# A change to a kernel

A Trainium2 kernel in Tile for eight cores. Each change is traced through the code before it is run; then its result is given, and at the end why.

## The inputs

From the reference program:

~~~python
kernel_name = 'mk_perceiver_d1_seqx_r4_88d1f6'
~~~

The reference program's inputs, by name, type and shape, before any split over the cores:

~~~text
x: bfloat16 [64, 64, 256]
ctx_1024: bfloat16 [64, 256, 256]
L0_xattn_Wq: bfloat16 [256, 1024]
L0_xattn_Wkv: bfloat16 [256, 2048]
L0_xattn_Wo: bfloat16 [1024, 256]
L0_xattn_bo: bfloat16 [256]
L0_attn_Wq: bfloat16 [256, 256]
L0_attn_Wk: bfloat16 [256, 256]
L0_attn_Wv: bfloat16 [256, 256]
L0_attn_ln_gamma: bfloat16 [256]
L0_attn_ln_beta: bfloat16 [256]
L0_ffn_w1: bfloat16 [1024, 256]
L0_ffn_conv_w: bfloat16 [1024, 1, 3]
L0_ffn_conv_b: bfloat16 [1024]
L0_ffn_w2: bfloat16 [256, 1024]
~~~

## The kernel

This version passes the check below.

~~~python
from concourse import bass, mybir
F32 = mybir.dt.float32
BF = mybir.dt.bfloat16
I32 = mybir.dt.int32
ALU = mybir.AluOpType
ACTF = mybir.ActivationFunctionType
AX = mybir.AxisListType
MAGIC = 12582912.0
def input_shard_spec():
    s = ("core_a", "core_b", "hbm")
    return {"x": (s, None, None), "ctx_1024": (s, None, None)}
class Kern:
    def __init__(self, tc, ins, outs):
        self.tc, self.nc, self.ins, self.outs = tc, tc.nc, ins, outs
    def load_weights(self):
        nc, ins, w = self.nc, self.ins, self.wp
        t = {}
        xs, cxs = [], []
        xv = ins["x"][:, :, :].rearrange("b t d -> (b t) d")
        cv = ins["ctx_1024"][:, :, :].rearrange("b (c p) d -> p (b c) d", p=128)
        def pair(i):
            x = w.tile([128, 256], BF, name="x%d" % i)
            nc.sync.dma_start(x[:], xv[i * 128:(i + 1) * 128, :])
            cx = w.tile([128, 4, 256], BF, name="cx%d" % i)
            nc.sync.dma_start(cx[:], cv[:, i * 4:(i + 1) * 4, :])
            xs.append(x)
            cxs.append(cx)
        def mat(nm, src, pat, shape, **kw):
            t[nm] = w.tile(shape, BF, name=nm)
            nc.sync.dma_start(t[nm][:], src.rearrange(pat, p=128))
        pair(0)
        mat("wq", ins["L0_xattn_Wq"][:, :], "(c p) n -> p c n", [128, 2, 1024])
        wkv = ins["L0_xattn_Wkv"][:, :]
        mat("wk", wkv[:, 0:1024], "(c p) n -> p c n", [128, 2, 1024])
        mat("wv", wkv[:, 1024:2048], "(c p) n -> p c n", [128, 2, 1024])
        pair(1)
        mat("wo", ins["L0_xattn_Wo"][:, :], "(j p) n -> p j n", [128, 8, 256])
        for k in ("Wq", "Wk", "Wv"):
            mat("a" + k, ins["L0_attn_" + k][:, :], "(c p) n -> p c n", [128, 2, 256])
        mat("w1", ins["L0_ffn_w1"][:, :], "(j p) n -> p j n", [128, 8, 256])
        for nm, key in (("bo", "L0_xattn_bo"), ("gam", "L0_attn_ln_gamma"), ("bet", "L0_attn_ln_beta")):
            t[nm] = w.tile([128, 256], BF, name=nm)
            nc.sync.dma_start(t[nm][:], ins[key][:].rearrange("(o n) -> o n", o=1).broadcast_to((128, 256)))
        t["cw"] = w.tile([128, 1024, 3], BF, name="cw")
        nc.sync.dma_start(t["cw"][:].rearrange("p c k -> p (c k)"),
                          ins["L0_ffn_conv_w"][:, 0, :].rearrange("(o c) k -> o (c k)", o=1).broadcast_to((128, 3072)))
        self.cbz = w.tile([128, 1024], BF, name="cbz")
        nc.gpsimd.memset(self.cbz[:], 0.0)
        nc.sync.dma_start(self.cbz[0:1, :], ins["L0_ffn_conv_b"][:].rearrange("(o n) -> o n", o=1))
        mat("w2", ins["L0_ffn_w2"][:, :], "(c p) n -> p c n", [128, 2, 1024])
        pair(2)
        pair(3)
        self.t, self.xs, self.cxs = t, xs, cxs
    def consts(self):
        nc, w = self.nc, self.wp
        self.idf = w.tile([128, 128], F32, name="idf")
        nc.gpsimd.memset(self.idf[:], 1.0)
        nc.gpsimd.affine_select(out=self.idf[:], in_=self.idf[:], pattern=[[-1, 128]], base=0,
                                channel_multiplier=1, compare_op=ALU.is_equal, fill=0.0)
        self.idb = w.tile([128, 128], BF, name="idb")
        nc.vector.tensor_copy(self.idb[:], self.idf[:])
        self.ones = w.tile([128, 128], F32, name="ones")
        nc.vector.memset(self.ones[:], 1.0)
        self.halfb = w.tile([128, 128], BF, name="halfb")
        nc.vector.memset(self.halfb[:], 0.5)
        self.mhalf = w.tile([128, 1], F32, name="mhalf")
        nc.vector.memset(self.mhalf[:], -0.5)
        io = w.tile([128, 64], I32, name="io")
        d0 = w.tile([128, 64], F32, name="d0")
        d1 = w.tile([128, 64], F32, name="d1")
        self.dist = w.tile([128, 64], F32, name="dist")
        for b in range(2):
            sl = slice(64 * b, 64 * b + 64)
            nc.gpsimd.iota(io[sl, :], pattern=[[1, 64]], base=0, channel_multiplier=-1)
        nc.vector.tensor_copy(d0[:], io[:])
        nc.vector.tensor_scalar(out=d1[:], in0=d0[:], scalar1=-1.0, scalar2=None, op0=ALU.mult)
        nc.vector.tensor_tensor(out=d0[:], in0=d0[:], in1=d1[:], op=ALU.max)
        nc.vector.tensor_scalar(out=self.dist[:], in0=d0[:], scalar1=1.0 / 1024.0, scalar2=None, op0=ALU.mult)
    def tern_scale(self, src, name):
        nc, w = self.nc, self.wp
        s = w.tile([128, 1], F32, name=name + "_s")
        junk = self.bg.tile([128, 2048], BF, name="junk", tag="PT")
        nc.scalar.activation(out=junk[:], in_=src, func=ACTF.Abs, accum_out=s[:])
        ps = self.bank("n")
        nc.tensor.matmul(ps[:, 0:1], self.ones[:], s[:], start=True, stop=True)
        m = w.tile([128, 1], F32, name=name + "_m")
        nc.vector.tensor_scalar(out=m[:], in0=ps[:, 0:1], scalar1=1.0 / 262144.0, scalar2=1e-5, op0=ALU.mult, op1=ALU.max)
        hp = w.tile([128, 1], F32, name=name + "_hp")
        hn = w.tile([128, 1], F32, name=name + "_hn")
        nc.vector.tensor_scalar(out=hp[:], in0=m[:], scalar1=0.5, scalar2=None, op0=ALU.mult)
        nc.vector.tensor_scalar(out=hn[:], in0=m[:], scalar1=-0.5, scalar2=None, op0=ALU.mult)
        return m, hp, hn
    def ternary(self, src, hp, hn, name, shape):
        nc = self.nc
        a = self.bg.tile(shape, BF, name=name + "_a", tag="th", bufs=3)
        nc.vector.tensor_scalar(out=a[:], in0=src[:], scalar1=hn[:], scalar2=None, op0=ALU.is_lt)
        o = self.bg.tile(shape, BF, name=name + "_t", tag="th", bufs=3)
        nc.vector.tensor_scalar(out=o[:], in0=src[:], scalar1=hp[:], scalar2=None, op0=ALU.is_gt)
        nc.vector.tensor_tensor(out=o[:], in0=o[:], in1=a[:], op=ALU.subtract)
        return o
    def tr(self, out, in_):
        self.nc.tensor.transpose(out, in_, self.idb[:])
    def prep_x(self):
        nc, w, t = self.nc, self.wp, self.t
        self.wkT = w.tile([128, 8, 256], BF, name="wkT")
        for half in range(2):
            ps = self.bank("n", BF)
            for jj in range(4):
                for c in range(2):
                    j = half * 4 + jj
                    self.tr(ps[:, jj * 256 + c * 128: jj * 256 + c * 128 + 128], t["wk"][:, c, j * 128:(j + 1) * 128])
            nc.vector.tensor_copy(self.wkT[:, half * 4:half * 4 + 4, :], ps[:].rearrange("p (j n) -> p j n", j=4))
    def prep_rest(self):
        nc, w, t = self.nc, self.wp, self.t
        self.aT = {}
        for k in ("Wq", "Wk", "Wv"):
            o = w.tile([128, 2, 256], BF, name="T" + k)
            ps = self.bank("a", BF)
            for ic in range(2):
                for oc in range(2):
                    self.tr(ps[:, ic * 256 + oc * 128: ic * 256 + oc * 128 + 128], t["a" + k][:, oc, ic * 128:(ic + 1) * 128])
            nc.vector.tensor_copy(o[:], ps[:, 0:512].rearrange("p (j n) -> p j n", j=2))
            self.aT[k] = o
        yield
        self.m1, hp, hn = self.tern_scale(t["w1"][:].rearrange("p j n -> p (j n)"), "w1s")
        T1 = self.ternary(t["w1"], hp, hn, "w1q", [128, 8, 256])
        yield
        cwc = self.bg.tile([128, 3, 1024], BF, name="cwc", tag="PT")
        nc.scalar.activation(out=cwc[:], in_=t["cw"][:].rearrange("p c k -> p k c"), func=ACTF.Copy, scale=0.5)
        self.w1T = w.tile([128, 3, 2, 1024], BF, name="w1T")
        t1T = self.bg.tile([128, 2, 1024], BF, name="t1T", tag="th", bufs=3)
        for c in range(2):
            ps = self.bank("n", BF)
            for j in range(8):
                self.tr(ps[:, j * 128:(j + 1) * 128], T1[:, j, c * 128:(c + 1) * 128])
            nc.vector.tensor_copy(t1T[:, c], ps[:])
        for k in range(3):
            for c in range(2):
                nc.vector.tensor_tensor(out=self.w1T[:, k, c], in0=t1T[:, c], in1=cwc[:, k], op=ALU.mult)
        yield
        self.m2, hp, hn = self.tern_scale(t["w2"][:].rearrange("p j n -> p (j n)"), "w2s")
        T2 = self.ternary(t["w2"], hp, hn, "w2q", [128, 2, 1024])
        yield
        self.w2T = w.tile([128, 8, 256], BF, name="w2T")
        for half in range(2):
            ps = self.bank("n", BF)
            for jj in range(4):
                for c in range(2):
                    j = half * 4 + jj
                    self.tr(ps[:, jj * 256 + c * 128: jj * 256 + c * 128 + 128], T2[:, c, j * 128:(j + 1) * 128])
            nc.vector.tensor_copy(self.w2T[:, half * 4:half * 4 + 4, :], ps[:].rearrange("p (j n) -> p j n", j=4))
        yield
    def rstd(self, var, tag):
        nc, s = self.nc, self.sm
        rs = s.tile([128, 1], F32, name=tag + "rs")
        ve = s.tile([128, 1], F32, name=tag + "ve")
        nc.vector.tensor_scalar(out=ve[:], in0=var, scalar1=1e-5, scalar2=None, op0=ALU.add)
        nc.gpsimd.tensor_tensor(out=rs[:], in0=ve[:], in1=self.mhalf[:], op=ALU.pow)
        return rs
    def stats(self, src, tag):
        nc, s = self.nc, self.sm
        st = s.tile([128, 6], F32, name=tag + "st")
        nc.vector.bn_stats(out=st[:], in_=src)
        ag = s.tile([128, 2], F32, name=tag + "ag")
        nc.vector.bn_aggr(out=ag[:], in_=st[:])
        return ag
    def ln(self, src, out, tag):
        nc, s = self.nc, self.sm
        st = s.tile([128, 6], F32, name=tag + "st")
        nc.vector.bn_stats(out=st[:], in_=src)
        ag = s.tile([128, 2], F32, name=tag + "ag")
        nc.vector.bn_aggr(out=ag[:], in_=st[:])
        rs = self.rstd(ag[:, 1:2], tag)
        nc.vector.tensor_scalar(out=out, in0=src, scalar1=ag[:, 0:1], scalar2=rs[:], op0=ALU.subtract, op1=ALU.mult)
    def bank(self, tag, dt=F32):
        return self.ps.tile([128, 512] if dt == F32 else [128, 1024], dt, name="ps" + tag, tag=tag, bufs=self.banks[tag])
    def front(self, i, d):
        nc, s, b, t = self.nc, self.sm, self.bg, self.t
        x, cx = self.xs[i], self.cxs[i]
        xn = b.tile([128, 256], BF, name="xn")
        self.ln(x[:], xn[:], "l1")
        cxT = d["cxT"] = b.tile([128, 2, 512], BF, name="cxT")
        pc = self.bank("f", BF)
        for c in range(2):
            for k in range(4):
                self.tr(pc[:, c * 512 + k * 128: c * 512 + (k + 1) * 128], cx[:, k, c * 128:(c + 1) * 128])
        nc.vector.tensor_copy(cxT[:], pc[:].rearrange("p (c n) -> p c n", c=2))
        yield
        xnT = self.trans2(xn, "xnT", "f")
        yield
        qT = b.tile([128, 8, 128], BF, name="qT")
        for hh in range(2):
            ps = self.bank("f")
            for j in range(hh * 4, hh * 4 + 4):
                for c in range(2):
                    nc.tensor.matmul(ps[:, (j % 4) * 128:(j % 4 + 1) * 128], t["wq"][:, c, j * 128:(j + 1) * 128], xnT[:, c, :], start=(c == 0), stop=(c == 1))
            nc.scalar.copy(qT[:, hh * 4:hh * 4 + 4], ps[:].rearrange("p (j n) -> p j n", j=4))
            yield
        qp = d["qp"] = b.tile([128, 2, 2, 8, 2, 64], BF, name="qp")
        for hh in range(2):
            for c in range(2):
                pp = [self.bank("f") for _ in range(2)]
                for j in range(4):
                    for par in range(2):
                        jj = hh * 4 + j
                        nc.tensor.matmul(pp[par][:, j * 128:(j + 1) * 128], self.wkT[par * 64:par * 64 + 64, jj, c * 128:(c + 1) * 128],
                                         qT[par * 64:par * 64 + 64, jj, :], start=True, stop=True)
                for par in range(2):
                    nc.scalar.copy(qp[:, c, hh, par * 4:par * 4 + 4].rearrange("p a b q -> p (a b q)"), pp[par][:])
                yield
        V = d["V"] = b.tile([128, 4, 16, 65], BF, name="V")
        nc.gpsimd.memset(V[:, :, :, 64:65], 1.0)
        for k in range(4):
            for n in range(2):
                ps = self.bank("f")
                for c in range(2):
                    nc.tensor.matmul(ps[:], cxT[:, c, k * 128:(k + 1) * 128], t["wv"][:, c, n * 512:(n + 1) * 512], start=(c == 0), stop=(c == 1))
                nc.scalar.copy(V[:, k, n * 8:n * 8 + 8, 0:64], ps[:].rearrange("p (h d) -> p h d", h=8))
                yield
    def back(self, i, d):
        nc, s, b, t = self.nc, self.sm, self.bg, self.t
        cxT, qp, V, x = d["cxT"], d["qp"], d["V"], self.xs[i]
        xb = b.tile([128, 256], F32, name="xb")
        nc.gpsimd.tensor_tensor(out=xb[:], in0=x[:], in1=t["bo"][:], op=ALU.add)
        PT = b.tile([128, 4, 2, 8, 64], BF, name="PT")
        o = b.tile([128, 16, 64], BF, name="o")
        for hh in range(2):
            for k in range(4):
                ps = self.bank("b")
                for c in range(2):
                    nc.tensor.matmul(ps[:], cxT[:, c, k * 128:(k + 1) * 128], qp[:, c, hh, :, k // 2, :], start=(c == 0), stop=(c == 1))
                nc.scalar.activation(out=PT[:, k, hh].rearrange("p a q -> p (a q)"), in_=ps[:], func=ACTF.Exp, scale=0.125)
                yield
            for g in range(2):
                po = self.bank("b")
                for hl in range(4):
                    h = hh * 8 + g * 4 + hl
                    for bb in range(2):
                        for kc in range(2):
                            nc.tensor.matmul(po[bb * 64:bb * 64 + 64, hl * 65:hl * 65 + 65], PT[:, bb * 2 + kc, hh, (h % 2) * 4 + (h % 8) // 2, :],
                                             V[:, bb * 2 + kc, h, :], start=(kc == 0), stop=(kc == 1))
                pv = po[:, 0:260].rearrange("p (h e) -> p h e", h=4)
                h0 = hh * 8 + g * 4
                r = self.sums[:, i, h0:h0 + 4]
                nc.vector.reciprocal(out=r, in_=pv[:, :, 64])
                nc.vector.tensor_tensor(out=o[:, h0:h0 + 4, :], in0=pv[:, :, 0:64],
                                        in1=r.rearrange("p (h o) -> p h o", o=1).broadcast_to((128, 4, 64)), op=ALU.mult)
                yield
        oT = b.tile([128, 8, 128], BF, name="oT")
        pp = self.bank("b", BF)
        of = o[:].rearrange("p h d -> p (h d)")
        for j in range(8):
            self.tr(pp[:, j * 128:(j + 1) * 128], of[:, j * 128:(j + 1) * 128])
        nc.vector.tensor_copy(oT[:].rearrange("p j n -> p (j n)"), pp[:])
        yield
        pw = self.bank("b")
        for j in range(8):
            nc.tensor.matmul(pw[:, 0:256], oT[:, j], t["wo"][:, j], start=(j == 0), stop=(j == 7))
        x1 = b.tile([128, 256], F32, name="x1")
        nc.vector.tensor_tensor(out=x1[:], in0=pw[:, 0:256], in1=xb[:], op=ALU.add)
        d["x1"] = x1
        yield
    def trans2(self, src, name, tag):
        nc = self.nc
        o = self.bg.tile([128, 2, 128], BF, name=name)
        pp = self.bank(tag, BF)
        for c in range(2):
            self.tr(pp[:, c * 128:(c + 1) * 128], src[:, c * 128:(c + 1) * 128])
        nc.vector.tensor_copy(o[:], pp[:, 0:256].rearrange("p (c n) -> p c n", c=2))
        return o
    def attn(self, i, x1, out):
        nc, s, b, t = self.nc, self.sm, self.bg, self.t
        y = b.tile([128, 256], BF, name="y")
        self.ln(x1[:], y[:], "l2")
        xb = b.tile([128, 256], F32, name="x1b", tag="xb")
        nc.gpsimd.tensor_tensor(out=xb[:], in0=x1[:], in1=t["bet"][:], op=ALU.add)
        yield
        yT = self.trans2(y, "yT", "a")
        yield
        pq = self.bank("a")[:].rearrange("p (a n) -> p a n", a=4)
        for w, k in enumerate(("Wq", "Wk")):
            for ec in range(2):
                for c in range(2):
                    nc.tensor.matmul(pq[:, w * 2 + ec], self.aT[k][:, c, ec * 128:(ec + 1) * 128], yT[:, c], start=(c == 0), stop=(c == 1))
        k2 = b.tile([128, 2, 128], BF, name="k2")
        nc.scalar.copy(k2[:], pq[:, 2:4])
        q2 = b.tile([128, 2, 2, 2, 64], BF, name="q2")
        for par in range(2):
            nc.vector.tensor_scalar(out=q2[:, :, :, par, :], in0=pq[:, 0:2].rearrange("p c (b k) -> p c b k", b=2),
                                    scalar1=self.pmask[:, par:par + 1], scalar2=None, op0=ALU.mult)
        pv = self.bank("a")
        for c in range(2):
            nc.tensor.matmul(pv[:, 0:256], yT[:, c], self.aT["Wv"][:, c, :], start=(c == 0), stop=(c == 1))
        v2 = b.tile([128, 16, 17], BF, name="v2")
        nc.gpsimd.memset(v2[:, :, 16:17], 1.0)
        nc.scalar.copy(v2[:, :, 0:16], pv[:, 0:256].rearrange("p (h d) -> p h d", h=16))
        yield
        S = b.tile([128, 4, 4, 64], F32, name="S", tag="th", bufs=3)
        for i4 in range(4):
            pb = self.bank("a")
            for ec in range(2):
                for bb in range(2):
                    nc.tensor.matmul(pb[bb * 64:bb * 64 + 64, ec * 128:(ec + 1) * 128], k2[i4 * 32:i4 * 32 + 32, ec, bb * 64:bb * 64 + 64],
                                     q2[i4 * 32:i4 * 32 + 32, ec, bb].rearrange("p r k -> p (r k)"), start=True, stop=True,
                                     tile_position=(i4 * 32, bb * 64))
            nc.vector.tensor_tensor(out=S[:, i4], in0=pb[:, 0:256].rearrange("p (e k) -> p e k", e=4),
                                    in1=self.dist[:].rearrange("p (o k) -> p o k", o=1).broadcast_to((128, 4, 64)), op=ALU.mult)
        yield
        P = b.tile([128, 4, 4, 64], BF, name="P2")
        nc.scalar.activation(out=P[:].rearrange("p a b q -> p (a b q)"), in_=S[:].rearrange("p a b q -> p (a b q)"), func=ACTF.Exp)
        yield
        po = self.bank("a")
        for h in range(16):
            ec, i4, par = h // 8, (h % 8) // 2, h % 2
            for bb in range(2):
                bs = slice(bb * 64, bb * 64 + 64)
                nc.tensor.matmul(po[bs, h * 17:(h + 1) * 17], P[bs, i4, ec * 2 + par, :], v2[bs, h, :], start=True, stop=True,
                                 tile_position=(bb * 64, bb * 64))
        pov = po[:, 0:272].rearrange("p (h e) -> p h e", h=16)
        r = self.sums[:, i, 16:32]
        nc.vector.reciprocal(out=r, in_=pov[:, :, 16])
        ao = b.tile([128, 16, 16], F32, name="ao")
        nc.vector.tensor_tensor(out=ao[:], in0=pov[:, :, 0:16], in1=r.rearrange("p (h o) -> p h o", o=1).broadcast_to((128, 16, 16)), op=ALU.mult)
        yield
        af = ao[:].rearrange("p h d -> p (h d)")
        ag = self.stats(af, "l3")
        rs = self.rstd(ag[:, 1:2], "l3")
        nc.vector.scalar_tensor_tensor(out=af, in0=af, scalar=ag[:, 0:1], in1=t["gam"][:], op0=ALU.subtract, op1=ALU.mult)
        x2 = b.tile([128, 256], F32, name="x2")
        nc.vector.scalar_tensor_tensor(out=x2[:], in0=af, scalar=rs[:], in1=xb[:], op0=ALU.mult, op1=ALU.add)
        out.append(x2)
        yield
    def ffn(self, x2, res):
        nc, s, b, t = self.nc, self.sm, self.bg, self.t
        ag = self.stats(x2[:], "l4")
        rs = self.rstd(ag[:, 1:2], "l4")
        z = b.tile([128, 256], F32, name="z")
        nc.vector.tensor_scalar(out=z[:], in0=x2[:], scalar1=ag[:, 0:1], scalar2=None, op0=ALU.subtract)
        am = s.tile([128, 1], F32, name="am")
        nc.vector.tensor_reduce(out=am[:], in_=z[:], axis=AX.X, op=ALU.max, apply_absolute_value=True)
        nc.vector.tensor_scalar(out=am[:], in0=am[:], scalar1=rs[:], scalar2=1e-5, op0=ALU.mult, op1=ALU.max)
        sc = s.tile([128, 1], F32, name="sc")
        nc.vector.reciprocal(out=sc[:], in_=am[:])
        nc.vector.tensor_scalar(out=sc[:], in0=sc[:], scalar1=rs[:], scalar2=127.0, op0=ALU.mult, op1=ALU.mult)
        dq = s.tile([128, 1], F32, name="dq")
        nc.vector.tensor_scalar(out=dq[:], in0=am[:], scalar1=self.m1[:], scalar2=1.0 / 127.0, op0=ALU.mult, op1=ALU.mult)
        nc.vector.tensor_scalar(out=z[:], in0=z[:], scalar1=sc[:], scalar2=MAGIC, op0=ALU.mult, op1=ALU.add)
        zq = b.tile([128, 256], BF, name="zq")
        nc.vector.tensor_scalar(out=zq[:], in0=z[:], scalar1=MAGIC, scalar2=dq[:], op0=ALU.subtract, op1=ALU.mult)
        zT = b.tile([128, 3, 2, 2, 64], BF, name="zT")
        nc.gpsimd.memset(zT[:], 0.0)
        yield
        pp = self.bank("n", BF)
        for c in range(2):
            self.tr(pp[:, c * 128:(c + 1) * 128], zq[:, c * 128:(c + 1) * 128])
        pv = pp[:, 0:256].rearrange("p (c b n) -> p c b n", c=2, b=2)
        nc.vector.tensor_copy(zT[:, 1], pv)
        nc.scalar.copy(zT[:, 0, :, :, 1:64], pv[:, :, :, 0:63])
        nc.vector.tensor_copy(zT[:, 2, :, :, 0:63], pv[:, :, :, 1:64])
        yield
        h = b.tile([128, 1024], F32, name="h", tag="th", bufs=3)
        for n in range(2):
            ns = slice(n * 512, n * 512 + 512)
            ph = self.bank("n")
            nc.tensor.matmul(ph[:], self.halfb[:], self.cbz[:, ns], start=True, stop=False)
            for k in (1, 0, 2):
                for c in range(2):
                    nc.tensor.matmul(ph[:], zT[:, k, c].rearrange("p b n -> p (b n)"), self.w1T[:, k, c, ns], start=False, stop=(k == 2 and c == 1))
            nc.scalar.activation(out=h[:, ns], in_=ph[:], func=ACTF.Tanh)
            nc.vector.scalar_tensor_tensor(out=h[:, ns], in0=h[:, ns], scalar=1.0, in1=ph[:], op0=ALU.add, op1=ALU.mult)
            yield
        am = s.tile([128, 1], F32, name="am2")
        nc.vector.tensor_reduce(out=am[:], in_=h[:], axis=AX.X, op=ALU.max, apply_absolute_value=True)
        nc.vector.tensor_scalar(out=am[:], in0=am[:], scalar1=1e-5, scalar2=1.0 / 127.0, op0=ALU.max, op1=ALU.mult)
        sc = s.tile([128, 1], F32, name="sc2")
        nc.vector.reciprocal(out=sc[:], in_=am[:])
        dq = s.tile([128, 1], F32, name="dq2")
        nc.vector.tensor_tensor(out=dq[:], in0=am[:], in1=self.m2[:], op=ALU.mult)
        hq = b.tile([128, 1024], BF, name="hq")
        hT = b.tile([128, 8, 128], BF, name="hT")
        pp = self.bank("n", BF)[:].rearrange("p (j n) -> p j n", j=8)
        for n in range(2):
            ns = slice(n * 512, n * 512 + 512)
            nc.vector.tensor_scalar(out=h[:, ns], in0=h[:, ns], scalar1=sc[:], scalar2=MAGIC, op0=ALU.mult, op1=ALU.add)
            nc.vector.tensor_scalar(out=hq[:, ns], in0=h[:, ns], scalar1=MAGIC, scalar2=None, op0=ALU.subtract)
            for j in range(4 * n, 4 * n + 4):
                self.tr(pp[:, j], hq[:, j * 128:(j + 1) * 128])
        yield
        nc.vector.tensor_copy(hT[:], pp)
        pf = self.bank("n")
        for j in range(8):
            nc.tensor.matmul(pf[:, 0:256], hT[:, j], self.w2T[:, j], start=(j == 0), stop=(j == 7))
        nc.vector.scalar_tensor_tensor(out=res, in0=pf[:, 0:256], scalar=dq[:], in1=x2[:], op0=ALU.mult, op1=ALU.add)
    def run(self):
        tc, nc = self.tc, self.nc
        with tc.sbuf_pool(name="w", bufs=1) as self.wp, tc.sbuf_pool(name="sm", bufs=3) as self.sm, \
                tc.sbuf_pool(name="bg", bufs=2) as self.bg, tc.psum_pool(name="ps", bufs=1) as self.ps:
            self.banks = {"f": 2, "b": 2, "a": 2, "n": 2}
            self.load_weights()
            self.consts()
            self.pmask = self.wp.tile([128, 2], F32, name="pmask")
            for par in range(2):
                nc.vector.tensor_reduce(out=self.pmask[:, par:par + 1],
                                        in_=self.idf[:].rearrange("p (a r d) -> p a r d", a=4, r=2)[:, :, par, :],
                                        axis=AX.XY, op=ALU.add)
            self.sums = self.wp.tile([128, 4, 32], F32, name="sums")
            mine = [self.wp.tile([128, 256], BF, name="mine%d" % i) for i in range(4)]
            every = [self.wp.tile([128, 8, 256], BF, name="every%d" % i) for i in range(4)]
            ov = self.outs[0][:, :, :].rearrange("(r i b) t d -> i (b t) r d", r=8, i=4)
            with tc.collective(replica_groups=[list(range(8))], shared_outs=[e[:] for e in every], sems=4) as cc:
                ds = [{} for _ in range(4)]
                def chain(i):
                    o = []
                    yield from self.attn(i, ds[i]["x1"], o)
                    yield from self.ffn(o[0], mine[i][:])
                    cc.remote_dma_broadcast_einops(every[i][:], mine[i][:], remote_sem=cc.sems[i], repeat="R p f -> S p R f")
                    cc.wait_inc(cc.sems[i], 16, acquire=[every[i][:]])
                    nc.sync.dma_start(out=ov[i], in_=every[i][:])
                def weave(*gs):
                    gs = list(gs)
                    while gs:
                        for g in list(gs):
                            if next(g, gs) is gs:
                                gs.remove(g)
                self.prep_x()
                weave(self.front(0, ds[0]))
                weave(self.back(0, ds[0]), self.front(1, ds[1]), self.prep_rest())
                weave(chain(0), self.back(1, ds[1]), self.front(2, ds[2]))
                weave(chain(1), self.back(2, ds[2]), self.front(3, ds[3]))
                weave(chain(2), self.back(3, ds[3]))
                weave(chain(3))
def kernel(tc, ins, outs):
    Kern(tc, ins, outs).run()
~~~

## The check

Each version is built for the chip and then run in the instruction-level simulator with its race detector on. The run must end, and the outputs must be finite and agree with the reference within bounds. A version can fail by a data race, a semaphore race, a deadlock, NaN or inf, wrong values, a read of memory that it has not written, or a refusal by the build. The simulator fills memory that was never written with NaN and refuses most reads of bytes that still belong to an earlier tile. Tile gives a tile its slot at its first write; tiles of one tag take their slots in the order in which the code first writes them, while other ready work may be reordered; a deadlock over slots is found when the kernel is built.

## Change 1, to the kernel above

~~~diff
--- before.py
+++ after.py
@@ -78,11 +78,13 @@
         nc.vector.tensor_scalar(out=self.dist[:], in0=d0[:], scalar1=1.0 / 1024.0, scalar2=None, op0=ALU.mult)
     def tern_scale(self, src, name):
         nc, w = self.nc, self.wp
-        s = w.tile([128, 1], F32, name=name + "_s")
-        junk = self.bg.tile([128, 2048], BF, name="junk", tag="PT")
-        nc.scalar.activation(out=junk[:], in_=src, func=ACTF.Abs, accum_out=s[:])
+        s = w.tile([128, 4], F32, name=name + "_s")
+        for q in range(4):
+            junk = self.bg.tile([128, 512], BF, name="junk")
+            nc.scalar.activation(out=junk[:], in_=src[:, q * 512:(q + 1) * 512], func=ACTF.Abs, accum_out=s[:, q:q + 1])
         ps = self.bank("n")
-        nc.tensor.matmul(ps[:, 0:1], self.ones[:], s[:], start=True, stop=True)
+        for q in range(4):
+            nc.tensor.matmul(ps[:, 0:1], self.ones[:], s[:, q:q + 1], start=(q == 0), stop=(q == 3))
         m = w.tile([128, 1], F32, name=name + "_m")
         nc.vector.tensor_scalar(out=m[:], in0=ps[:, 0:1], scalar1=1.0 / 262144.0, scalar2=1e-5, op0=ALU.mult, op1=ALU.max)
         hp = w.tile([128, 1], F32, name=name + "_hp")
@@ -126,7 +128,10 @@
         T1 = self.ternary(t["w1"], hp, hn, "w1q", [128, 8, 256])
         yield
         cwc = self.bg.tile([128, 3, 1024], BF, name="cwc", tag="PT")
-        nc.scalar.activation(out=cwc[:], in_=t["cw"][:].rearrange("p c k -> p k c"), func=ACTF.Copy, scale=0.5)
+        for k in range(3):
+            for c in range(2):
+                cs = slice(c * 512, c * 512 + 512)
+                nc.gpsimd.tensor_scalar(out=cwc[:, k, cs], in0=t["cw"][:, cs, k], scalar1=0.5, scalar2=None, op0=ALU.mult)
         self.w1T = w.tile([128, 3, 2, 1024], BF, name="w1T")
         t1T = self.bg.tile([128, 2, 1024], BF, name="t1T", tag="th", bufs=3)
         for c in range(2):
@@ -177,10 +182,18 @@
     def front(self, i, d):
         nc, s, b, t = self.nc, self.sm, self.bg, self.t
         x, cx = self.xs[i], self.cxs[i]
+        tags = ["f", "f", "n", "f", "f", "a"] if i == 0 else ["f"]
+        nb = [0]
+        def bank(dt=F32):
+            nb[0] += 1
+            return self.bank(tags[nb[0] % len(tags)], dt)
+        def evac(dst, src):
+            self.evn += 1
+            (nc.vector.tensor_copy if self.evn % (2, 4, 8, 8)[i] == 0 else nc.scalar.copy)(dst, src)
         xn = b.tile([128, 256], BF, name="xn")
         self.ln(x[:], xn[:], "l1")
         cxT = d["cxT"] = b.tile([128, 2, 512], BF, name="cxT")
-        pc = self.bank("f", BF)
+        pc = bank(BF)
         for c in range(2):
             for k in range(4):
                 self.tr(pc[:, c * 512 + k * 128: c * 512 + (k + 1) * 128], cx[:, k, c * 128:(c + 1) * 128])
@@ -190,32 +203,34 @@
         yield
         qT = b.tile([128, 8, 128], BF, name="qT")
         for hh in range(2):
-            ps = self.bank("f")
+            ps = bank()
             for j in range(hh * 4, hh * 4 + 4):
                 for c in range(2):
                     nc.tensor.matmul(ps[:, (j % 4) * 128:(j % 4 + 1) * 128], t["wq"][:, c, j * 128:(j + 1) * 128], xnT[:, c, :], start=(c == 0), stop=(c == 1))
-            nc.scalar.copy(qT[:, hh * 4:hh * 4 + 4], ps[:].rearrange("p (j n) -> p j n", j=4))
+            evac(qT[:, hh * 4:hh * 4 + 4], ps[:].rearrange("p (j n) -> p j n", j=4))
             yield
         qp = d["qp"] = b.tile([128, 2, 2, 8, 2, 64], BF, name="qp")
         for hh in range(2):
             for c in range(2):
-                pp = [self.bank("f") for _ in range(2)]
+                pp = [bank() for _ in range(2)]
                 for j in range(4):
                     for par in range(2):
                         jj = hh * 4 + j
                         nc.tensor.matmul(pp[par][:, j * 128:(j + 1) * 128], self.wkT[par * 64:par * 64 + 64, jj, c * 128:(c + 1) * 128],
                                          qT[par * 64:par * 64 + 64, jj, :], start=True, stop=True)
                 for par in range(2):
-                    nc.scalar.copy(qp[:, c, hh, par * 4:par * 4 + 4].rearrange("p a b q -> p (a b q)"), pp[par][:])
+                    evac(qp[:, c, hh, par * 4:par * 4 + 4].rearrange("p a b q -> p (a b q)"), pp[par][:])
                 yield
+        d["nv"] = 0
         V = d["V"] = b.tile([128, 4, 16, 65], BF, name="V")
         nc.gpsimd.memset(V[:, :, :, 64:65], 1.0)
-        for k in range(4):
-            for n in range(2):
-                ps = self.bank("f")
+        for n in range(2):
+            for k in range(4):
+                ps = bank()
                 for c in range(2):
                     nc.tensor.matmul(ps[:], cxT[:, c, k * 128:(k + 1) * 128], t["wv"][:, c, n * 512:(n + 1) * 512], start=(c == 0), stop=(c == 1))
-                nc.scalar.copy(V[:, k, n * 8:n * 8 + 8, 0:64], ps[:].rearrange("p (h d) -> p h d", h=8))
+                evac(V[:, k, n * 8:n * 8 + 8, 0:64], ps[:].rearrange("p (h d) -> p h d", h=8))
+                d["nv"] = n * 4 + k + 1
                 yield
     def back(self, i, d):
         nc, s, b, t = self.nc, self.sm, self.bg, self.t
@@ -230,6 +245,8 @@
                 for c in range(2):
                     nc.tensor.matmul(ps[:], cxT[:, c, k * 128:(k + 1) * 128], qp[:, c, hh, :, k // 2, :], start=(c == 0), stop=(c == 1))
                 nc.scalar.activation(out=PT[:, k, hh].rearrange("p a q -> p (a q)"), in_=ps[:], func=ACTF.Exp, scale=0.125)
+                yield
+            while d["nv"] < hh * 4 + 4:
                 yield
             for g in range(2):
                 po = self.bank("b")
@@ -409,25 +426,43 @@
             ov = self.outs[0][:, :, :].rearrange("(r i b) t d -> i (b t) r d", r=8, i=4)
             with tc.collective(replica_groups=[list(range(8))], shared_outs=[e[:] for e in every], sems=4) as cc:
                 ds = [{} for _ in range(4)]
-                def chain(i):
-                    o = []
-                    yield from self.attn(i, ds[i]["x1"], o)
-                    yield from self.ffn(o[0], mine[i][:])
-                    cc.remote_dma_broadcast_einops(every[i][:], mine[i][:], remote_sem=cc.sems[i], repeat="R p f -> S p R f")
-                    cc.wait_inc(cc.sems[i], 16, acquire=[every[i][:]])
-                    nc.sync.dma_start(out=ov[i], in_=every[i][:])
-                def weave(*gs):
-                    gs = list(gs)
-                    while gs:
-                        for g in list(gs):
-                            if next(g, gs) is gs:
-                                gs.remove(g)
+                self.evn = 0
+                def fronts():
+                    for i in range(4):
+                        yield from self.front(i, ds[i])
+                        ds[i]["front"] = True
+                def backs():
+                    for i in range(4):
+                        while "qp" not in ds[i] or "V" not in ds[i]:
+                            yield
+                        yield from self.back(i, ds[i])
+                def attns():
+                    for i in range(4):
+                        while "x1" not in ds[i] or not self.ready:
+                            yield
+                        o = []
+                        yield from self.attn(i, ds[i]["x1"], o)
+                        ds[i]["x2"] = o[0]
+                def ffns():
+                    for i in range(4):
+                        while "x2" not in ds[i]:
+                            yield
+                        yield from self.ffn(ds[i]["x2"], mine[i][:])
+                        cc.remote_dma_broadcast_einops(every[i][:], mine[i][:], remote_sem=cc.sems[i], repeat="R p f -> S p R f")
+                        cc.wait_inc(cc.sems[i], 16, acquire=[every[i][:]])
+                        nc.sync.dma_start(out=ov[i], in_=every[i][:])
+                def prep():
+                    yield from self.prep_rest()
+                    self.ready = True
+                self.ready = False
                 self.prep_x()
-                weave(self.front(0, ds[0]))
-                weave(self.back(0, ds[0]), self.front(1, ds[1]), self.prep_rest())
-                weave(chain(0), self.back(1, ds[1]), self.front(2, ds[2]))
-                weave(chain(1), self.back(2, ds[2]), self.front(3, ds[3]))
-                weave(chain(2), self.back(3, ds[3]))
-                weave(chain(3))
+                F, B, A, N, P = fronts(), backs(), attns(), ffns(), prep()
+                for _ in range(8):
+                    next(F)
+                live = [N, A, B, F, P]
+                while live:
+                    for g in list(live):
+                        if next(g, live) is live:
+                            live.remove(g)
 def kernel(tc, ins, outs):
     Kern(tc, ins, outs).run()
~~~

### Trace

1. The hunks, in order.
- `tern_scale`: `s` grows to [128, 4]; `junk` becomes [128, 512] under its own tag instead of `PT`; four Abs activations and four accumulating matmuls into `ps[:, 0:1]` (tag `n`).
- `cwc`: one ScalarE copy becomes six `nc.gpsimd.tensor_scalar` pieces, 3 taps by 2 halves.
- `front`: a local `bank` rotates tags f/n/a for i = 0; `evac` alternates VectorE and ScalarE; the V loop runs n outside k; `d["nv"]` counts pieces.
- `back`: waits on `nv` before the PV groups.
- `run`: five generators N, A, B, F, P replace the staged weaves; flags are `qp`, `V`, `x1`, `x2` and `ready`.

2. `tern_scale`. The slices `src[:, q * 512:(q + 1) * 512]` for q = 0..3 cover 0..2047, the full flattened width of both w1 (8×256) and w2 (2×1024). Each activation writes its own column of `s`, so all four columns are written before the matmuls read them. The matmuls use `start=(q == 0), stop=(q == 3)` on one column of one bank. The Trainium skill's PSUM page says the first clears the written-bits of the bank and the later ones add. Nothing else writes that bank between them, since `ps` is a live tile of its own. The sum equals the old one up to fp32 rounding, so `m` keeps its meaning.

3. `cwc`. Is the GpSimd form legal, and is every element written? Both operands are SBUF (`t["cw"]`, `cwc`), so the ban on GpSimd in PSUM is not touched. k = 0..2 with cs = 0..511 and 512..1023 writes all 3×1024 elements. Scaling bf16 by 0.5 is exact. The readers are the `w1T` products after it in the code. Closed.

4. Space. Removing `junk` from `PT` adds 2×1024 B. Is there room? Pool `w`: the loads come to 47,616 B; constants 2,592; wkT 4,096; aT 3,072; w1T 12,288; w2T 4,096; pmask, scales and sums 800; mine 2,048; every 16,384. That is 92,992, padding each small tile to 32 B. Pool `bg`, one buffer: PT 8,192, junk 1,024, xn 512, cxT 2,048, xnT 512, qT 2,048, qp 8,192, V 8,320, xb 1,024, o 2,048, oT 2,048, x1 1,024, y/yT/k2 1,536, q2 1,024, v2 544, P2 2,048, ao/x2/z 3,072, zq 512, zT 1,536, hq/hT 4,096. That is 51,360, doubled 102,720. `th` is 3×4,096 = 12,288. `sm` is 22 tags×3×32 = 2,112. The total is 210,112 B against about 208 KiB = 212,992 B. It fits with about 2,700 B left.

5. Bank rotation in `front(0)`. `nb` is incremented before indexing: call 1 gives f (pc), 2 n, 3 f (qT), pairs 4/5 f,a; 6/7 f,f; 8/9 n,f; 10/11 f,a; V calls 12..19 f,f,n,f,f,a,f,f. Can a pair need more slots than its tag has? The worst is f,f, and f has two. Each bank is written and evacuated before the next yield, so none is held across the n and a banks of `prep_rest`. The two `par` matmuls use different row tiles, but `pp[0]` and `pp[1]` are two live tiles and so two banks. F32 [128, 512] and BF [128, 1024] are both one bank of 2 KiB.

6. `evac`. `nc.vector.tensor_copy` and `nc.scalar.copy` both take (dst, src). Both engines may read PSUM, and the destinations are SBUF. `self.evn = 0` precedes the first `next(F)`. The index `[i]` covers i = 0..3.

7. Trips of the scheduler. Eight `next(F)` calls cover cxT, xnT, two qT and four qp steps; all of qp0 is then issued. In round 1, B finds no "V" and yields; F creates V, memsets the ones column and writes n=0, k=0 (nv = 1). In round 2, B starts `back(0)`. By round 5 it has issued k = 3 and nv is 5. At round 6 the test `d["nv"] < hh * 4 + 4` is 4 for hh = 0: passed.

8. Does nv = 4 cover what PV reads? hh = 0 uses heads 0..7 over all k. With n outside, nv = 4 means n = 0, k = 0..3, and `V[:, k, n * 8:n * 8 + 8, 0:64]` is heads 0..7. For hh = 1 the bound is 8, all pieces. The scores need complete `qp` and `cxT`; `d["V"]` is assigned only after the qp loops, and backs tests for it. Every read is thus coded after its write.

9. Prep. P's pieces run in rounds 1..5 and `self.ready = True` is reached in round 6. `x1` of block 0 appears in round 15, so A starts `attn(0)` in round 16, with `aT`, m1, m2, w1T and w2T already issued. `ffn(0)` starts in round 24, after `ds[0]["x2"]` is set in round 23.

10. Slots, middle and last trips. Does the free-running F create a cycle over two-slot tags? `front` has 16 yields, `back` 14. front(1) starts in round 9, its V in round 17, back(1) in round 18. front(2) starts in round 25, when back(0) ended at 16, so cxT2, qp2 and V2 follow the last coded read of block 0. front(3) starts in round 41, after back(1) ended at 32. No third tile precedes the readers of the first.
- `PT`: PT0 (round 2), cwc (round 3), PT1 (round 18), PT2; each wants a slot whose readers are coded earlier.
- `xb`: xb0, x1b0 (round 16), xb1 (round 18), x1b1 (round 32), xb2 (round 34). x1b0's last read is in round 22, xb1's in round 31.
- `th`: a1, T1, t1T, a2, T2, S0, h0, S1. T2's slot waits for the T1 transposes, coded earlier.

11. Does any polling loop spin for ever while building? P and F do not wait on others; B waits on F, A on B and P, N on A. All end. The sentinel `next(g, live) is live` removes a finished generator from `live` while a copy is walked.

12. The collective. Broadcast, `wait_inc` and output DMA keep one `cc.sems[i]` per block in the order 0..3, with no second use of a semaphore. `mine[i]` is written once by `ffn`. The body of `wait_inc` is not printed.

13. Weighing. No fault was found. The riskiest new access is the PV read of V while half of V is still unissued; `while d["nv"] < hh * 4 + 4:` together with the n-outer loop closes it. Space is the next risk, and it fits by about 2,700 B. The version is expected to build and match the reference.

Verdict before the run: it passes the check (chance of passing: 89 in 100).

### Result

The version passed the check.

## Why change 1 passed

A near version read memory that it had not written, or went out of bounds:

~~~text
concourse.bass_interp.WorkerFailure: Worker process crashed during simulation: 1 (exit code 1), 2 (exit code 1), 3 (exit code 1), 4 (exit code 1), 5 (exit code 1), 6 (exit code 1), 7 (exit code 1), 8 (exit code 1)
Worker 1 raised RuntimeError: Attempt to read data for sbuf tensor V_304 (id: 57) accessed memory that's partially uninitialized
(The other workers' errors are in this exception's `raised`, and on stderr.)
~~~

From that version to this one:

~~~diff
--- before.py
+++ after.py
@@ -222,12 +222,14 @@
                     evac(qp[:, c, hh, par * 4:par * 4 + 4].rearrange("p a b q -> p (a b q)"), pp[par][:])
                 yield
+        d["nv"] = 0
         V = d["V"] = b.tile([128, 4, 16, 65], BF, name="V")
         nc.gpsimd.memset(V[:, :, :, 64:65], 1.0)
-        for k in range(4):
-            for n in range(2):
+        for n in range(2):
+            for k in range(4):
                 ps = bank()
                 for c in range(2):
                     nc.tensor.matmul(ps[:], cxT[:, c, k * 128:(k + 1) * 128], t["wv"][:, c, n * 512:(n + 1) * 512], start=(c == 0), stop=(c == 1))
                 evac(V[:, k, n * 8:n * 8 + 8, 0:64], ps[:].rearrange("p (h d) -> p h d", h=8))
+                d["nv"] = n * 4 + k + 1
                 yield
     def back(self, i, d):
@@ -244,4 +246,6 @@
                     nc.tensor.matmul(ps[:], cxT[:, c, k * 128:(k + 1) * 128], qp[:, c, hh, :, k // 2, :], start=(c == 0), stop=(c == 1))
                 nc.scalar.activation(out=PT[:, k, hh].rearrange("p a q -> p (a q)"), in_=ps[:], func=ACTF.Exp, scale=0.125)
+                yield
+            while d["nv"] < hh * 4 + 4:
                 yield
             for g in range(2):
~~~

The easiest place to break is the PV matmul in `back`, which reads `V[:, bb * 2 + kc, h, :]` while `front` is still issuing V. The deciding rule comes from the code and the message: a read coded before its write gets no dependency on that write and meets unwritten bytes.

B starts `back(0)` in round 2 and reaches PV in round 6, when F has issued five of eight V pieces. With `for n in range(2):` outside, those are n = 0 with k = 0..3, and n = 1 with k = 0. Heads 0..7 are complete. hh = 1 reaches its PV in round 12, after the eighth piece in round 8. Later blocks keep the same offset: V from round 17, `back(1)` from round 18. So `while d["nv"] < hh * 4 + 4:` never spins here; it states the bound, and the loop order makes that bound mean the right heads.

In the near version k was outside: five pieces cover k = 0 and 1 whole and k = 2 for n = 0. Head 0 at bb = 1, kc = 1 reads k = 3, where only the ones column from `nc.gpsimd.memset(V[:, :, :, 64:65], 1.0)` exists. That fits "partially uninitialized" on `V_304`, likely block 0's V. The guard with the old loop order is not run.

On a chip. No chip run of this version is shown, and a pass in the simulator leaves that open.

The trace in hindsight. The forecast was right. Steps 7 and 8 decided it: five V pieces at round 6, and n-outer order making four pieces equal heads 0..7.

Step 13 is false in "while half of V is still unissued": by step 7's own count nv is 5, so three of eight pieces remain. Step 1's "`evac` alternates VectorE and ScalarE" holds for block 0 only: `self.evn % (2, 4, 8, 8)[i] == 0` gives VectorE every fourth evacuation in block 1 and every eighth in blocks 2 and 3.

The other numbers recount correctly: 210,112 B with about 2,700 B left, the bank rotation of calls 1 to 19, and the rounds 9, 16 to 18, 23 to 25, 32, 34 and 41.

Step 12 left the body of `wait_inc` open. It only declares the count; the output DMA's read of `every[i]` waits for 16 through `acquire=`. The pass settles the space and slot doubts for the build.

To carry over. When generators are interleaved and a consumer may start before its producer ends, count the pieces issued at each consumer read, and check that the piece counter and the producer's loop order name exactly the slices read.
